# A change to a kernel

A Trainium2 kernel in Tile. Each change is traced through the code before it is run; then its result is given, and at the end why.

## The inputs

From the reference program:

~~~python
kernel_name = 'mk_seq_postln_d1_jaxref_r4_21fde0'
_drawn_inputs = setup_inputs
def setup_inputs(seed: int=0):
    np.random.seed(seed)
    _w = jnp.asarray
    def _L0_attn_setup():
        import jax, jax.numpy as jnp
        import numpy as np
        D_MODEL = 512
        NUM_HEADS = 16
        HEAD_DIM = D_MODEL // NUM_HEADS
        def _rotary(x, head_dim):
            T = x.shape[-2]
            pos = jnp.arange(T, dtype=jnp.float32)[:, None]
            dim = jnp.arange(head_dim // 2, dtype=jnp.float32)[None, :]
            angle = pos * (1.0 / jnp.power(10000.0, 2.0 * dim / head_dim))
            cos = jnp.cos(angle)
            sin = jnp.sin(angle)
            x1 = x[..., :head_dim // 2]
            x2 = x[..., head_dim // 2:]
            return jnp.concatenate([x1 * cos - x2 * sin, x2 * cos + x1 * sin], axis=-1)
        key = jax.random.key(seed)
        ks = jax.random.split(key, 9)
        B, T, D, H, HD = (2, 512, D_MODEL, NUM_HEADS, HEAD_DIM)
        s = 1.0 / np.sqrt(D)
        return {'x': jax.random.normal(ks[0], (B, T, D), jnp.float32), 'Wq': jax.random.normal(ks[1], (D, D), jnp.float32) * s, 'bq': jnp.zeros((D,), jnp.float32), 'Wk': jax.random.normal(ks[2], (D, HD), jnp.float32) * s, 'bk': jnp.zeros((HD,), jnp.float32), 'Wv': jax.random.normal(ks[3], (D, HD), jnp.float32) * s, 'bv': jnp.zeros((HD,), jnp.float32), 'Wo': jax.random.normal(ks[4], (D, D), jnp.float32) * s, 'bo': jnp.zeros((D,), jnp.float32)}
    _L0_attn_in = _L0_attn_setup()
    def _L0_ffn_setup():
        import jax, jax.numpy as jnp
        import numpy as np
        EPS = 1e-08
        def _quantize(w):
            gamma = jnp.mean(jnp.abs(w))
            return jnp.clip(jnp.round(w / (gamma + EPS)), -1.0, 1.0)
        def _bitlinear(x, w):
            return jnp.matmul(x, _quantize(w).T)
        key = jax.random.key(seed)
        k1, k2, k3, k4 = jax.random.split(key, 4)
        d, h = (512, 1408)
        x = jax.random.normal(k1, (4, 512, d), dtype=jnp.float32)
        w1 = jax.random.normal(k2, (h, d), dtype=jnp.float32)
        w2 = jax.random.normal(k3, (h, d), dtype=jnp.float32)
        w3 = jax.random.normal(k4, (d, h), dtype=jnp.float32)
        return {'x': x, 'w1': w1, 'w2': w2, 'w3': w3}
    _L0_ffn_in = _L0_ffn_setup()
    _d = {'L0_attn_x': _L0_attn_in['x'], 'L0_attn_Wq': _L0_attn_in['Wq'], 'L0_attn_bq': _L0_attn_in['bq'], 'L0_attn_Wk': _L0_attn_in['Wk'], 'L0_attn_bk': _L0_attn_in['bk'], 'L0_attn_Wv': _L0_attn_in['Wv'], 'L0_attn_bv': _L0_attn_in['bv'], 'L0_attn_Wo': _L0_attn_in['Wo'], 'L0_attn_bo': _L0_attn_in['bo'], 'L0_ffn_w1': _L0_ffn_in['w1'], 'L0_ffn_w2': _L0_ffn_in['w2'], 'L0_ffn_w3': _L0_ffn_in['w3']}
    _x0 = _d['L0_attn_x']
    _d['L0_attn_x'] = jax.random.normal(jax.random.fold_in(jax.random.key(seed), 1), (4, 512, 512), dtype=_x0.dtype)
    del _x0
    return _d
def setup_inputs(seed=0):
    import zlib
    import numpy as np
    out = dict(_drawn_inputs(seed))
    spreads = {'L0_attn_bq': (0.0, 0.553),
     'L0_attn_bk': (0.0, 0.764),
     'L0_attn_bv': (0.0, 0.1),
     'L0_attn_bo': (0.0, 0.1)}
    factors = {}
    for name, (base, spread) in spreads.items():
        noise = np.random.default_rng([zlib.crc32(name.encode()), seed]).standard_normal(out[name].shape)
        drawn = base * np.exp(spread * noise) if base else spread * noise
        out[name] = jnp.asarray(drawn.astype(out[name].dtype))
    for name, factor in factors.items():
        out[name] = (out[name] * factor).astype(out[name].dtype)
    return out
~~~

## The kernel

This version passes the check below.

~~~python
from contextlib import ExitStack
import concourse.bass as bass
import concourse.tile as tile
from concourse import mybir
from concourse.bass import ts
from concourse.masks import make_identity
from concourse._compat import with_exitstack
F32 = mybir.dt.float32
F32R = mybir.dt.float32r
BF16 = mybir.dt.bfloat16
AF = mybir.ActivationFunctionType
ALU = mybir.AluOpType
AX = mybir.AxisListType
PSUM = bass.MemoryType.PSUM
DRAM = bass.MemoryType.DRAM
P = 128
HD = 32
HALF = HD // 2
LN_EPS = 1e-5
Q_EPS = 1e-8
@with_exitstack
def postln_block(
    ctx: ExitStack,
    tc: tile.TileContext,
    x: bass.AP,
    xT: bass.AP,
    wq: bass.AP,
    bq: bass.AP,
    wkv: bass.AP,
    bkv: bass.AP,
    wo: bass.AP,
    bo: bass.AP,
    wf: bass.AP,
    cos: bass.AP,
    sin: bass.AP,
    out: bass.AP,
):
    nc = tc.nc
    B, T, D = x.shape
    NC = D // P
    NT = T // P
    NF = wf.shape[1]
    NG = P // HD
    SCALE = 1.0 / float(HD) ** 0.5
    W = 512
    const = ctx.enter_context(tc.tile_pool(name="const", bufs=1))
    small = ctx.enter_context(tc.tile_pool(name="small", bufs=2))
    work = ctx.enter_context(tc.tile_pool(name="work", bufs=2))
    xp = ctx.enter_context(tc.tile_pool(name="xp", bufs=8))
    hp = ctx.enter_context(tc.tile_pool(name="hp", bufs=12))
    wp = ctx.enter_context(tc.tile_pool(name="wp", bufs=4))
    esp = ctx.enter_context(tc.tile_pool(name="esp", bufs=6))
    dram = ctx.enter_context(tc.tile_pool(name="dram", bufs=1, space=DRAM))
    ps_sc = ctx.enter_context(tc.tile_pool(name="ps_sc", bufs=2, space=PSUM))
    ps_acc = ctx.enter_context(tc.tile_pool(name="ps_acc", bufs=1, space=PSUM))
    ps_mm = ctx.enter_context(tc.tile_pool(name="ps_mm", bufs=2, space=PSUM))
    pin = tc.keep_in_program_order
    def mm(out, lhsT, rhs, start, stop):
        tc.keep_in_program_order(nc.tensor.matmul(out, lhsT=lhsT, rhs=rhs, start=start, stop=stop))
    def transpose(out, in_, identity):
        tc.keep_in_program_order(nc.tensor.transpose(out, in_, identity))
    ident = const.tile([P, P], F32, name="ident")
    make_identity(nc, ident)
    ones = const.tile([P, P], F32, name="ones")
    nc.gpsimd.memset(ones, 1.0)
    ones_r = const.tile([P, P], F32R, name="ones_r")
    nc.gpsimd.memset(ones_r.bitcast(F32), 1.0)
    eps_t = const.tile([P, 1], F32, name="eps_t")
    nc.gpsimd.memset(eps_t, LN_EPS)
    wkv_sb = const.tile([P, NC, P], F32, name="wkv_sb")
    wq_sb = const.tile([P, NC, D], F32, name="wq_sb")
    wo_sb = const.tile([P, NC, D], F32, name="wo_sb")
    bq_sb = const.tile([P, NC], F32, name="bq_sb")
    bkv_sb = const.tile([P, 1], F32, name="bkv_sb")
    bo_sb = const.tile([P, D], F32, name="bo_sb")
    cos_sb = const.tile([P, T], F32, name="cos_sb")
    sin_sb = const.tile([P, T], F32, name="sin_sb")
    class Batch:
        pass
    batches = [Batch() for _ in range(B)]
    def load_xT(b):
        batches[b].xT = work.tile([P, NC, T], F32, tag="xT", name="xT", bufs=1)
        for c in range(NC):
            nc.sync.dma_start(out=batches[b].xT[:, c, :], in_=xT[b, :, c, :])
    nc.sync.dma_start(out=wkv_sb, in_=wkv.rearrange("(c p) m -> p c m", p=P))
    load_xT(0)
    nc.sync.dma_start(out=bkv_sb, in_=bkv)
    nc.sync.dma_start(out=bq_sb, in_=bq)
    nc.sync.dma_start(out=cos_sb, in_=cos)
    nc.sync.dma_start(out=sin_sb, in_=sin)
    for c in range(NC):
        nc.sync.dma_start(out=wq_sb[:, c, :], in_=wq[ts(c, P), :])
    kept = [[dram.tile([P, W], F32R, name=f"w{m}_{f}") for f in range(NF)] for m in range(3)]
    def quantized():
        jobs = [(m, last, f) for m in range(3) for last in (False, True) for f in range(NF)]
        raws, part, hi = {}, {}, {}
        def load(k):
            if k < len(jobs):
                m, _, f = jobs[k]
                raws[k] = wp.tile([P, W], F32, tag="wd", name="raw", bufs=6)
                nc.sync.dma_start(out=raws[k], in_=wf[m, f])
        AHEAD = 4
        for k in range(AHEAD):
            load(k)
        for k, (m, last, f) in enumerate(jobs):
            load(k + AHEAD)
            raw = raws.pop(k)
            if not last:
                if f == 0:
                    part[m] = small.tile([P, NF], F32, tag="part", name="part")
                junk = small.tile([P, W], BF16, tag="sgn", name="junk")
                pin(nc.scalar.activation(junk, raw, AF.Abs, accum_out=part[m][:, f : f + 1]))
                if f == NF - 1:
                    row = small.tile([P, 1], F32, tag="row", name="row")
                    nc.vector.tensor_reduce(row, part[m], AX.X, ALU.add)
                    pg = ps_mm.tile([P, 1], F32, tag="mm", name="pg")
                    mm(pg, ones, row, True, True)
                    gamma = small.tile([P, 1], F32, tag="gamma", name="gamma")
                    nc.vector.tensor_scalar(gamma, pg, 1.0 / (NF * W * P), Q_EPS, ALU.mult, ALU.add)
                    hi[m] = small.tile([P, 1], F32, tag="hi", name="hi")
                    nc.vector.tensor_scalar(hi[m], gamma, 0.5, None, ALU.mult)
            else:
                sgn = small.tile([P, W], BF16, tag="sgn", name="sgn")
                pin(nc.scalar.activation(sgn, raw, AF.Sign, bias=hi[m]))
                q = wp.tile([P, W], F32R, tag="wg", name="q")
                pin(nc.vector.scalar_tensor_tensor(q, raw, hi[m], sgn, ALU.is_gt, ALU.min))
                nc.sync.dma_start(out=kept[m][f].bitcast(F32), in_=q.bitcast(F32))
            yield
    swap = [(i + HALF) % HD for i in range(HD)]
    def rotated(outs, src, bias, r, n, pool):
        w = work.tile([P, T], F32, tag="rot_b", name="w")
        a = work.tile([P, T], F32, tag="rot_c", name="a", bufs=1)
        if pool:
            nc.gpsimd.tensor_tensor(a[0:n], r[0:n], cos_sb[0:n], ALU.mult)
        else:
            nc.vector.scalar_tensor_tensor(a[0:n], src[0:n], bias[0:n], cos_sb[0:n], ALU.add, ALU.mult)
        nc.vector.stream_shuffle(w[0:n], r[0:n], swap)
        nc.vector.tensor_tensor(w[0:n], w[0:n], sin_sb[0:n], ALU.mult)
        for out, rows in outs:
            nc.vector.tensor_tensor(out, a[rows], w[rows], ALU.add)
    def project_in(b):
        s = batches[b]
        n = P - HD
        pk = ps_mm.tile([P, T], F32, tag="mm", name="pk")
        for c in range(NC):
            mm(pk, wkv_sb[:, c, :], s.xT[:, c, :], c == 0, c == NC - 1)
            if c == 1:
                yield -1.8
        kv = work.tile([P, T], F32, tag="rot_a", name="kv")
        nc.scalar.activation(kv, pk, AF.Identity, bias=bkv_sb)
        s.kT = work.tile([P, T], F32, tag="kT", name="kT")
        rotated(
            [(s.kT[0:n], slice(0, n)), (s.kT[n:P], slice(0, HD))], pk, bkv_sb, kv, n, b == 0
        )
        yield 1.8
        s.qT = work.tile([P, NC, T], F32, tag="qT", name="qT")
        s.q_ready = 0
        for c in range(NC):
            pq = ps_mm.tile([P, T], F32, tag="mm", name="pq")
            for d in range(NC):
                mm(pq, wq_sb[:, d, ts(c, P)], s.xT[:, d, :], d == 0, d == NC - 1)
                if d == 1:
                    yield -1.8
            r = work.tile([P, T], F32, tag="rot_a", name="r")
            nc.scalar.activation(r, pq, AF.Identity, bias=bq_sb[:, c : c + 1])
            rotated(
                [(s.qT[:, c, :], slice(0, P))], pq, bq_sb[:, c : c + 1], r, P, b == 0
            )
            if c == 0:
                pv = ps_mm.tile([P, NT, HD], F32, tag="mm", name="pv")
                for t in range(NT):
                    transpose(pv[:, t, :], kv[n:P, ts(t, P)], ident[n:P, n:P])
                s.v = work.tile([P, NT, HD], F32, tag="v", name="v")
                nc.scalar.copy(s.v, pv)
            s.q_ready = c + 1
            yield 1.8
        if b + 1 < B:
            load_xT(b + 1)
    def maxima(b, c, t):
        s = batches[b]
        assert s.q_ready > c
        if t == 0:
            s.mx[c] = small.tile([P, NG, NT], F32, tag="mx", name="mx")
        for j in range(2):
            ps = ps_sc.tile([P, 2, T], F32, tag="sc", name="ps")
            for i in range(2):
                rows = ts(2 * j + i, HD)
                mm(ps[:, i, :], s.qT[rows, c, ts(t, P)], s.kT[rows, :], True, True)
            with tc.high_priority():
                nc.vector.tensor_reduce(s.mx[c][:, 2 * j : 2 * j + 2, t], ps, AX.X, ALU.max)
    def spread(b, c):
        s = batches[b]
        pm = ps_mm.tile([NG * NT, P], F32, tag="mm", name="pm")
        transpose(pm, s.mx[c].rearrange("p i t -> p (i t)"), ident)
        m = small.tile([NG * NT, 2, P], F32R, tag="m", name="m")
        mH, mL = m[:, 0, :], m[:, 1, :]
        nc.scalar.mul(mH, pm, -1.0)
        nc.vector.scalar_tensor_tensor(mL, pm, -1.0, mH.bitcast(F32), ALU.mult, ALU.subtract)
        s.negm[c] = work.tile([P, T], F32R, tag="negm", name="negm", bufs=3)
        rows = dram.tile([2, NG, T], F32, tag="rows", name="rows", bufs=3)
        nc.sync.dma_start(
            out=rows.rearrange("n i (t k) -> (i t) n k", k=P), in_=m.bitcast(F32)
        )
        for n in range(2):
            nc.sync.dma_start(
                out=s.negm[c].bitcast(F32).rearrange("(i r) k -> i r k", r=HD)[:, n],
                in_=rows[n],
            )
    def scores(b, c, t):
        s = batches[b]
        pss = []
        for j in range(2):
            ps = ps_sc.tile([P, 2, T], F32, tag="sc", name="ps")
            pss.append(ps)
            for i in range(2):
                rows = ts(2 * j + i, HD)
                mm(ps[:, i, :], s.kT[rows, ts(t, P)], s.qT[rows, c, :], True, False)
        for j, ps in enumerate(pss):
            for i in range(2):
                rows = slice(HD * (2 * j + i), HD * (2 * j + i) + 2)
                mm(ps[:, i, :], ones_r[rows, :], s.negm[c][rows, :], False, True)
        es = []
        for j, ps in enumerate(pss):
            e = esp.tile([P, 2, T], F32, tag="es", name="es")
            with tc.high_priority():
                nc.scalar.activation(e, ps, AF.Exp, scale=SCALE)
            es.append(e)
        if b > 0:
            if t == 0:
                s.first = es
            elif t == 1:
                s.total = [work.tile([P, 2, T], F32, tag=f"total{j}", name="total", bufs=1) for j in range(2)]
                for j in range(2):
                    nc.gpsimd.tensor_tensor(s.total[j], s.first[j], es[j], ALU.add)
            else:
                for j in range(2):
                    nc.gpsimd.tensor_tensor(s.total[j], s.total[j], es[j], ALU.add)
        return es
    def columns(out, left, right, start, stop):
        for i in range(NG):
            mm(out[ts(i, HD), :], left, right[i // 2][:, i % 2, :], start, stop)
    def weigh(b, c, t, es):
        s = batches[b]
        if t == 0:
            s.acc = ps_acc.tile([P, T], F32, tag="acc", name="acc")
            s.ctxT[c] = work.tile([P, T], F32, tag="ctxT", name="ctxT", bufs=6)
        columns(s.acc, s.v[:, t, :], es, t == 0, t == NT - 1)
        if b == 0:
            if t == 0:
                s.den = ps_acc.tile([P, T], F32, tag="den", name="den")
            columns(s.den, ones[:, 0:HD], es, t == 0, t == NT - 1)
        if t == NT - 1:
            nc.scalar.copy(s.ctxT[c], s.acc)
    def normalize(b, c):
        s = batches[b]
        if b > 0:
            s.den = ps_acc.tile([P, T], F32, tag="den", name="den")
            columns(s.den, ones[:, 0:HD], s.total, True, True)
        sums = work.tile([P, T], F32, tag="sums", name="sums", bufs=1)
        nc.scalar.copy(sums, s.den)
        flat = [dram.tile([NG, T], F32, tag=f"flat{i}", name="flat", bufs=3) for i in range(2)]
        nc.sync.dma_start(out=flat[0], in_=sums.rearrange("(i r) k -> i r k", r=HD)[:, 0])
        few = small.tile([P, NG * T // P], F32, tag="few", name="few")
        nc.sync.dma_start(out=few, in_=flat[0].rearrange("i (r j) -> (i r) j", r=HD))
        pin(nc.vector.reciprocal(few, few))
        nc.sync.dma_start(out=flat[1].rearrange("i (r j) -> (i r) j", r=HD), in_=few)
        rden = work.tile([P, T], F32, tag="rden", name="rden", bufs=1)
        for i in range(NG):
            nc.sync.dma_start(out=rden[ts(i, HD), :], in_=flat[1][i].partition_broadcast(HD))
        yield
        pin(nc.vector.tensor_tensor(s.ctxT[c], s.ctxT[c], rden, ALU.mult))
    def layernorm(hs, mv):
        rstd = small.tile([P, NT], F32, tag="rstd", name="rstd")
        nc.scalar.activation(rstd, mv[:, :, 1], AF.Sqrt, bias=eps_t)
        nc.vector.reciprocal(rstd, rstd)
        shift = small.tile([P, NT], F32, tag="shift", name="shift")
        nc.vector.scalar_tensor_tensor(shift, mv[:, :, 0], -1.0, rstd, ALU.mult, ALU.mult)
        for t, h in enumerate(hs):
            nc.scalar.activation(
                h, h, AF.Identity, bias=shift[:, t : t + 1], scale=rstd[:, t : t + 1]
            )
    def stats(h, mv, t):
        st = small.tile([P, 6], F32, tag="st", name="st", bufs=4)
        nc.vector.bn_stats(st, h)
        nc.vector.bn_aggr(mv[:, t, :], st)
    def load_x(b):
        batches[b].x = []
        for t in range(NT):
            xt = xp.tile([P, D], F32, tag="x", name="xt")
            nc.sync.dma_start(out=xt, in_=x[b, ts(t, P), :])
            nc.gpsimd.tensor_tensor(xt, xt, bo_sb, ALU.add)
            batches[b].x.append(xt)
    def project_out(b):
        s = batches[b]
        mv = small.tile([P, NT, 2], F32, tag="mv", name="mv")
        for t in range(NT):
            po = ps_mm.tile([P, D], F32, tag="mm", name="po")
            for c in range(NC):
                mm(po, s.ctxT[c][:, ts(t, P)], wo_sb[:, c, :], c == 0, c == NC - 1)
                if c == 1:
                    yield -1.8
            nc.vector.tensor_tensor(s.x[t], s.x[t], po, ALU.add)
            stats(s.x[t], mv, t)
            if t == NT - 1:
                layernorm(s.x, mv)
            yield 1.8
    def split(head, tail, whole):
        nc.scalar.copy(head, whole)
        nc.vector.tensor_tensor(tail, whole, head.bitcast(F32), ALU.subtract)
    def feed_forward(b):
        s = batches[b]
        y = [work.tile([P, NC, T], F32R, tag=f"y{i}", name=f"y{i}", bufs=1) for i in range(2)]
        for t in range(NT):
            pt = ps_mm.tile([P, NC, P], F32, tag="mm", name="pt")
            for c in range(NC):
                transpose(pt[:, c, :], s.x[t][:, ts(c, P)], ident)
            split(y[0][:, :, ts(t, P)], y[1][:, :, ts(t, P)], pt)
            yield 0.9
        mv = small.tile([P, NT, 2], F32, tag="mv2", name="mv2")
        half = (NF + 1) // 2
        for fs in (range(half), range(half, NF)):
            h = []
            for f in fs:
                ps = []
                for m in range(2):
                    w = wp.tile([P, NC, P], F32R, tag="wg", name="wg")
                    nc.sync.dma_start(
                        out=w.bitcast(F32).rearrange("p c m -> p (c m)"),
                        in_=kept[m][f].bitcast(F32),
                    )
                    g = ps_mm.tile([P, T], F32, tag="mm", name="gu")
                    for c in range(NC):
                        for i, part in enumerate(y):
                            mm(g, w[:, c, :], part[:, c, :], c == 0 and i == 0, c == NC - 1 and i == 1)
                    ps.append(g)
                    if m == 0:
                        th = work.tile([P, T], F32, tag="th", name="th")
                        nc.scalar.activation(th, g, AF.Tanh, scale=0.5)
                        yield 1.9
                hw = work.tile([P, T], F32, tag="hw", name="hw")
                nc.vector.scalar_tensor_tensor(hw, th, 1.0, ps[1], ALU.add, ALU.mult)
                parts = [hp.tile([P, T], F32R, tag="h", name=f"h{i}") for i in range(2)]
                split(*parts, hw)
                h.append(parts)
                yield 1.9
            w3 = []
            for f in fs:
                w = wp.tile([P, W], F32R, tag="wd", name="wd", bufs=6)
                nc.sync.dma_start(out=w.bitcast(F32), in_=kept[2][f].bitcast(F32))
                w3.append(w)
            for t in range(NT):
                po = ps_mm.tile([P, D], F32, tag="mm", name="po")
                for n, w in enumerate(w3):
                    for i in range(2):
                        mm(
                            po,
                            h[n][i][:, ts(t, P)],
                            w,
                            n == 0 and i == 0,
                            n == len(w3) - 1 and i == 1,
                        )
                nc.vector.scalar_tensor_tensor(s.x[t], po, 0.5, s.x[t], ALU.mult, ALU.add)
                if fs[0]:
                    stats(s.x[t], mv, t)
                    if t == NT - 1:
                        layernorm(s.x, mv)
                        for u in range(NT):
                            nc.sync.dma_start(out=out[b, ts(u, P), :], in_=s.x[u])
                yield 0.24 * 2 * len(w3)
    class Fill:
        def __init__(self):
            self.gens, self.first, self.due, self.open = [], [], 0.0, False
        def add(self, gen):
            self.gens.append(gen)
        def add_first(self, gen):
            self.first.append(gen)
        def one(self):
            if not self.open:
                self.gens, self.first = self.first + self.gens, []
            while self.gens:
                length = next(self.gens[0], None)
                if length is not None:
                    self.open = length < 0
                    return abs(length)
                self.gens.pop(0)
            return None
        def draw(self, us):
            self.due += us
            while self.due > 0.9:
                length = self.one()
                if length is None:
                    self.due = 0.0
                    break
                self.due -= length
    weights = quantized()
    def quantize(n=2):
        for _ in range(n):
            next(weights, None)
    for s in batches:
        s.negm, s.mx, s.ctxT = {}, {}, {}
    steps = [(b, c, t) for b in range(B) for c in range(NC) for t in range(NT)]
    LEAD = 6
    PER = NC * NT
    fill = Fill()
    fill.add(project_in(0))
    while not getattr(batches[0], "q_ready", 0):
        fill.one()
    nc.sync.dma_start(out=wo_sb, in_=wo.rearrange("(c p) m -> p c m", p=P))
    nc.sync.dma_start(out=bo_sb, in_=bo.partition_broadcast(P))
    fill.add(project_in(1))
    def find_maxima(n):
        if n >= len(steps):
            return
        b, c, t = steps[n]
        while batches[b].q_ready <= c:
            fill.one()
        maxima(*steps[n])
    for n in range(LEAD):
        find_maxima(n)
        quantize()
        fill.draw(1.8)
        if n == NT:
            spread(*steps[n - 1][:2])
    def feed(b):
        fill.add_first(project_out(b))
        fill.add(feed_forward(b))
    last = None
    late = []
    for n, (b, c, t) in enumerate(steps):
        if n % PER == 0:
            pace = 1.8 if b == 0 else (6.0 if b + 1 < B else 4.2)
        while late and n >= late[0][0]:
            late.pop(0)[1]()
        es = scores(b, c, t)
        if last is not None:
            weigh(*last)
        last = (b, c, t, es)
        if t == NT - 1:
            g = normalize(b, c)
            late.append((n + 2, lambda g=g: next(g)))
            late.append((n + 3, lambda g=g: next(g, None)))
            if c == NC - 1:
                late.append((n + 3, lambda b=b: feed(b)))
        if c == NC // 2 and t == 0:
            load_x(b)
        fill.draw(0.4 * pace)
        find_maxima(n + LEAD)
        quantize()
        fill.draw(0.6 * pace)
        m = n + LEAD
        if m % NT == 0 and m < len(steps) + 1:
            spread(*steps[m - 1][:2])
        if c == 0 and t == 0 and 0 < b < B - 1:
            fill.add_first(project_in(b + 1))
    weigh(*last)
    fill.draw(4.0)
    fill.draw(4.0)
    for when, do in late:
        fill.draw(4.0)
        do()
    while fill.one() is not None:
        pass
def kernel(
    L0_attn_x, L0_attn_Wq, L0_attn_bq, L0_attn_Wk, L0_attn_bk, L0_attn_Wv, L0_attn_bv,
    L0_attn_Wo, L0_attn_bo, L0_ffn_w1, L0_ffn_w2, L0_ffn_w3,
):
    import numpy as np
    import concourse.bacc as bacc
    from concourse.bass_utils import run_bass_kernel_spmd
    f32 = np.float32
    B, T, D = L0_attn_x.shape
    F = L0_ffn_w1.shape[0]
    NC, NF = D // P, F // P
    pos = np.arange(T, dtype=f32)[:, None]
    dim = np.arange(HALF, dtype=f32)[None, :]
    angle = pos * (f32(1.0) / np.power(f32(10000.0), f32(2.0) * dim / f32(HD)))
    c, s = np.cos(angle).T, np.sin(angle).T
    cos = np.tile(np.concatenate([c, c]), (P // HD, 1))
    sin = np.tile(np.concatenate([-s, s]), (P // HD, 1))
    def tiles(w):
        return np.asarray(w).reshape(NF, P, NC, P).transpose(0, 3, 2, 1).reshape(NF, P, D)
    wk, wv = np.asarray(L0_attn_Wk), np.asarray(L0_attn_Wv)
    bk, bv = np.asarray(L0_attn_bk), np.asarray(L0_attn_bv)
    ins = {
        "x": L0_attn_x,
        "xT": np.asarray(L0_attn_x).reshape(B, T, NC, P).transpose(0, 3, 2, 1),
        "wq": L0_attn_Wq,
        "bq": np.asarray(L0_attn_bq).reshape(-1, P).T,
        "wkv": np.concatenate([wk, wk, wk, wv], axis=1),
        "bkv": np.concatenate([bk, bk, bk, bv])[:, None],
        "wo": L0_attn_Wo,
        "bo": L0_attn_bo,
        "wf": np.stack(
            [tiles(L0_ffn_w1), tiles(L0_ffn_w2), np.asarray(L0_ffn_w3).T.reshape(NF, P, D)]
        ),
        "cos": cos,
        "sin": sin,
    }
    nc = bacc.Bacc("TRN2", target_bir_lowering=False, num_devices=1)
    arrays, args = {}, []
    for name, a in ins.items():
        a = np.ascontiguousarray(a)
        arrays[f"in_{name}"] = a
        args.append(
            nc.dram_tensor(f"in_{name}", a.shape, mybir.dt.from_np(a.dtype), kind="ExternalInput").ap()
        )
    args.append(nc.dram_tensor("out_0", L0_attn_x.shape, F32, kind="ExternalOutput").ap())
    with tile.TileContext(nc) as tc:
        postln_block(tc, *args)
    r = run_bass_kernel_spmd(nc, [arrays], core_ids=[0])
    return r.results[0]["out_0"]
~~~

## The check

Each version is built for the chip and then run in the instruction-level simulator with its race detector on. The run must end, and the outputs must be finite and agree with the reference within bounds. A version can fail by a data race, a semaphore race, a deadlock, NaN or inf, wrong values, a read of memory that it has not written, or a refusal by the build. The simulator fills memory that was never written with NaN and refuses most reads of bytes that still belong to an earlier tile. Tile gives a tile its slot at its first write; tiles of one tag take their slots in the order in which the code first writes them, while other ready work may be reordered; a deadlock over slots is found when the kernel is built. The race detector takes semaphore waits and drains, with what follows from them, as order. Queue order serves between TensorE's matmuls and transposes, except in the row-tile case below; on another engine it does not order a compute instruction's write after an earlier compute instruction's read, whatever the distance. It also counts as data races, when nothing orders them, two engines on one PSUM bank and 32-partition quadrant, reads included; two matmuls from different row tiles of one tiling mode into one bank and quadrant; and two Pool instructions in which different Q7 cores both read or both write the same 16 partitions, the cores being counted from each operand's start partition. A wait on an engine's compute instruction covers its earlier compute instructions. Most reads of SBUF or PSUM bytes last written under another tensor's name are refused, padding included.

## Change 1, to the kernel above

~~~diff
--- before.py
+++ after.py
@@ -47,7 +47,7 @@
     small = ctx.enter_context(tc.tile_pool(name="small", bufs=2))
     work = ctx.enter_context(tc.tile_pool(name="work", bufs=2))
     xp = ctx.enter_context(tc.tile_pool(name="xp", bufs=8))
-    hp = ctx.enter_context(tc.tile_pool(name="hp", bufs=12))
+    hp = ctx.enter_context(tc.tile_pool(name="hp", bufs=8))
     wp = ctx.enter_context(tc.tile_pool(name="wp", bufs=4))
     esp = ctx.enter_context(tc.tile_pool(name="esp", bufs=6))
     dram = ctx.enter_context(tc.tile_pool(name="dram", bufs=1, space=DRAM))
@@ -57,6 +57,8 @@
     pin = tc.keep_in_program_order
     def mm(out, lhsT, rhs, start, stop):
         tc.keep_in_program_order(nc.tensor.matmul(out, lhsT=lhsT, rhs=rhs, start=start, stop=stop))
+    def move(out, in_):
+        pin(nc.sync.dma_start(out=out, in_=in_))
     def transpose(out, in_, identity):
         tc.keep_in_program_order(nc.tensor.transpose(out, in_, identity))
     ident = const.tile([P, P], F32, name="ident")
@@ -81,15 +83,15 @@
     def load_xT(b):
         batches[b].xT = work.tile([P, NC, T], F32, tag="xT", name="xT", bufs=1)
         for c in range(NC):
-            nc.sync.dma_start(out=batches[b].xT[:, c, :], in_=xT[b, :, c, :])
-    nc.sync.dma_start(out=wkv_sb, in_=wkv.rearrange("(c p) m -> p c m", p=P))
+            move(batches[b].xT[:, c, :], xT[b, :, c, :])
+    move(wkv_sb, wkv.rearrange("(c p) m -> p c m", p=P))
     load_xT(0)
-    nc.sync.dma_start(out=bkv_sb, in_=bkv)
-    nc.sync.dma_start(out=bq_sb, in_=bq)
-    nc.sync.dma_start(out=cos_sb, in_=cos)
-    nc.sync.dma_start(out=sin_sb, in_=sin)
+    move(bkv_sb, bkv)
+    move(bq_sb, bq)
+    move(cos_sb, cos)
+    move(sin_sb, sin)
     for c in range(NC):
-        nc.sync.dma_start(out=wq_sb[:, c, :], in_=wq[ts(c, P), :])
+        move(wq_sb[:, c, :], wq[ts(c, P), :])
     kept = [[dram.tile([P, W], F32R, name=f"w{m}_{f}") for f in range(NF)] for m in range(3)]
     def quantized():
         jobs = [(m, last, f) for m in range(3) for last in (False, True) for f in range(NF)]
@@ -97,9 +99,9 @@
         def load(k):
             if k < len(jobs):
                 m, _, f = jobs[k]
-                raws[k] = wp.tile([P, W], F32, tag="wd", name="raw", bufs=6)
-                nc.sync.dma_start(out=raws[k], in_=wf[m, f])
-        AHEAD = 4
+                raws[k] = wp.tile([P, W], F32, tag="wd", name="raw", bufs=5)
+                nc.gpsimd.dma_start(out=raws[k], in_=wf[m, f])
+        AHEAD = 3
         for k in range(AHEAD):
             load(k)
         for k, (m, last, f) in enumerate(jobs):
@@ -124,7 +126,7 @@
                 pin(nc.scalar.activation(sgn, raw, AF.Sign, bias=hi[m]))
                 q = wp.tile([P, W], F32R, tag="wg", name="q")
                 pin(nc.vector.scalar_tensor_tensor(q, raw, hi[m], sgn, ALU.is_gt, ALU.min))
-                nc.sync.dma_start(out=kept[m][f].bitcast(F32), in_=q.bitcast(F32))
+                nc.gpsimd.dma_start(out=kept[m][f].bitcast(F32), in_=q.bitcast(F32))
             yield
     swap = [(i + HALF) % HD for i in range(HD)]
     def rotated(outs, src, bias, r, n, pool):
@@ -148,14 +150,15 @@
                 yield -1.8
         kv = work.tile([P, T], F32, tag="rot_a", name="kv")
         nc.scalar.activation(kv, pk, AF.Identity, bias=bkv_sb)
-        s.kT = work.tile([P, T], F32, tag="kT", name="kT")
+        s.kT = work.tile([P, T], F32, tag="kT", name="kT", bufs=3)
         rotated(
             [(s.kT[0:n], slice(0, n)), (s.kT[n:P], slice(0, HD))], pk, bkv_sb, kv, n, b == 0
         )
         yield 1.8
-        s.qT = work.tile([P, NC, T], F32, tag="qT", name="qT")
-        s.q_ready = 0
+        s.qT = []
         for c in range(NC):
+            while 2 * NC + 2 <= b * NC + c and now - NT * (b * NC + c - 2 * NC - 2) < NT:
+                yield 0
             pq = ps_mm.tile([P, T], F32, tag="mm", name="pq")
             for d in range(NC):
                 mm(pq, wq_sb[:, d, ts(c, P)], s.xT[:, d, :], d == 0, d == NC - 1)
@@ -163,29 +166,28 @@
                     yield -1.8
             r = work.tile([P, T], F32, tag="rot_a", name="r")
             nc.scalar.activation(r, pq, AF.Identity, bias=bq_sb[:, c : c + 1])
+            s.qT.append(work.tile([P, T], F32, tag="qT", name="qT", bufs=10))
             rotated(
-                [(s.qT[:, c, :], slice(0, P))], pq, bq_sb[:, c : c + 1], r, P, b == 0
+                [(s.qT[c], slice(0, P))], pq, bq_sb[:, c : c + 1], r, P, b == 0
             )
             if c == 0:
                 pv = ps_mm.tile([P, NT, HD], F32, tag="mm", name="pv")
                 for t in range(NT):
                     transpose(pv[:, t, :], kv[n:P, ts(t, P)], ident[n:P, n:P])
-                s.v = work.tile([P, NT, HD], F32, tag="v", name="v")
+                s.v = work.tile([P, NT, HD], F32, tag="v", name="v", bufs=3)
                 nc.scalar.copy(s.v, pv)
-            s.q_ready = c + 1
             yield 1.8
         if b + 1 < B:
             load_xT(b + 1)
     def maxima(b, c, t):
         s = batches[b]
-        assert s.q_ready > c
         if t == 0:
             s.mx[c] = small.tile([P, NG, NT], F32, tag="mx", name="mx")
         for j in range(2):
             ps = ps_sc.tile([P, 2, T], F32, tag="sc", name="ps")
             for i in range(2):
                 rows = ts(2 * j + i, HD)
-                mm(ps[:, i, :], s.qT[rows, c, ts(t, P)], s.kT[rows, :], True, True)
+                mm(ps[:, i, :], s.qT[c][rows, ts(t, P)], s.kT[rows, :], True, True)
             with tc.high_priority():
                 nc.vector.tensor_reduce(s.mx[c][:, 2 * j : 2 * j + 2, t], ps, AX.X, ALU.max)
     def spread(b, c):
@@ -197,15 +199,13 @@
         nc.scalar.mul(mH, pm, -1.0)
         nc.vector.scalar_tensor_tensor(mL, pm, -1.0, mH.bitcast(F32), ALU.mult, ALU.subtract)
         s.negm[c] = work.tile([P, T], F32R, tag="negm", name="negm", bufs=3)
+        yield
         rows = dram.tile([2, NG, T], F32, tag="rows", name="rows", bufs=3)
-        nc.sync.dma_start(
-            out=rows.rearrange("n i (t k) -> (i t) n k", k=P), in_=m.bitcast(F32)
-        )
+        move(rows.rearrange("n i (t k) -> (i t) n k", k=P), m.bitcast(F32))
+        yield
         for n in range(2):
-            nc.sync.dma_start(
-                out=s.negm[c].bitcast(F32).rearrange("(i r) k -> i r k", r=HD)[:, n],
-                in_=rows[n],
-            )
+            move(s.negm[c].bitcast(F32).rearrange("(i r) k -> i r k", r=HD)[:, n], rows[n])
+        yield
     def scores(b, c, t):
         s = batches[b]
         pss = []
@@ -214,7 +214,7 @@
             pss.append(ps)
             for i in range(2):
                 rows = ts(2 * j + i, HD)
-                mm(ps[:, i, :], s.kT[rows, ts(t, P)], s.qT[rows, c, :], True, False)
+                mm(ps[:, i, :], s.kT[rows, ts(t, P)], s.qT[c][rows, :], True, False)
         for j, ps in enumerate(pss):
             for i in range(2):
                 rows = slice(HD * (2 * j + i), HD * (2 * j + i) + 2)
@@ -258,17 +258,22 @@
             columns(s.den, ones[:, 0:HD], s.total, True, True)
         sums = work.tile([P, T], F32, tag="sums", name="sums", bufs=1)
         nc.scalar.copy(sums, s.den)
+        yield
         flat = [dram.tile([NG, T], F32, tag=f"flat{i}", name="flat", bufs=3) for i in range(2)]
-        nc.sync.dma_start(out=flat[0], in_=sums.rearrange("(i r) k -> i r k", r=HD)[:, 0])
+        move(flat[0], sums.rearrange("(i r) k -> i r k", r=HD)[:, 0])
+        yield
         few = small.tile([P, NG * T // P], F32, tag="few", name="few")
-        nc.sync.dma_start(out=few, in_=flat[0].rearrange("i (r j) -> (i r) j", r=HD))
+        move(few, flat[0].rearrange("i (r j) -> (i r) j", r=HD))
+        yield
         pin(nc.vector.reciprocal(few, few))
-        nc.sync.dma_start(out=flat[1].rearrange("i (r j) -> (i r) j", r=HD), in_=few)
+        move(flat[1].rearrange("i (r j) -> (i r) j", r=HD), few)
+        yield
         rden = work.tile([P, T], F32, tag="rden", name="rden", bufs=1)
         for i in range(NG):
-            nc.sync.dma_start(out=rden[ts(i, HD), :], in_=flat[1][i].partition_broadcast(HD))
+            move(rden[ts(i, HD), :], flat[1][i].partition_broadcast(HD))
         yield
         pin(nc.vector.tensor_tensor(s.ctxT[c], s.ctxT[c], rden, ALU.mult))
+        yield
     def layernorm(hs, mv):
         rstd = small.tile([P, NT], F32, tag="rstd", name="rstd")
         nc.scalar.activation(rstd, mv[:, :, 1], AF.Sqrt, bias=eps_t)
@@ -287,9 +292,17 @@
         batches[b].x = []
         for t in range(NT):
             xt = xp.tile([P, D], F32, tag="x", name="xt")
-            nc.sync.dma_start(out=xt, in_=x[b, ts(t, P), :])
+            move(xt, x[b, ts(t, P), :])
             nc.gpsimd.tensor_tensor(xt, xt, bo_sb, ALU.add)
             batches[b].x.append(xt)
+    def split(head, tail, whole):
+        nc.scalar.copy(head, whole)
+        nc.vector.tensor_tensor(tail, whole, head.bitcast(F32), ALU.subtract)
+    def load_weight(m, f):
+        tag, bufs = ("wd", 5) if m == 2 else ("wg", 4)
+        w = wp.tile([P, W], F32R, tag=tag, name=tag, bufs=bufs)
+        move(w.bitcast(F32), kept[m][f].bitcast(F32))
+        return w
     def project_out(b):
         s = batches[b]
         mv = small.tile([P, NT, 2], F32, tag="mv", name="mv")
@@ -304,50 +317,49 @@
             if t == NT - 1:
                 layernorm(s.x, mv)
             yield 1.8
-    def split(head, tail, whole):
-        nc.scalar.copy(head, whole)
-        nc.vector.tensor_tensor(tail, whole, head.bitcast(F32), ALU.subtract)
-    def feed_forward(b):
-        s = batches[b]
-        y = [work.tile([P, NC, T], F32R, tag=f"y{i}", name=f"y{i}", bufs=1) for i in range(2)]
+        ready = slot + 2
+        while slot < ready or (b and not batches[b - 1].y_done):
+            yield 0
+        s.y = [work.tile([P, NC, T], F32R, tag=f"y{i}", name=f"y{i}", bufs=1) for i in range(2)]
+        s.y_done = False
         for t in range(NT):
             pt = ps_mm.tile([P, NC, P], F32, tag="mm", name="pt")
             for c in range(NC):
                 transpose(pt[:, c, :], s.x[t][:, ts(c, P)], ident)
-            split(y[0][:, :, ts(t, P)], y[1][:, :, ts(t, P)], pt)
+            split(s.y[0][:, :, ts(t, P)], s.y[1][:, :, ts(t, P)], pt)
             yield 0.9
+        s.w = [load_weight(m, 0) for m in range(2)] + [load_weight(0, 1)]
+        fill.add(feed_forward(b))
+    def feed_forward(b):
+        s = batches[b]
         mv = small.tile([P, NT, 2], F32, tag="mv2", name="mv2")
-        half = (NF + 1) // 2
-        for fs in (range(half), range(half, NF)):
-            h = []
+        after = [(m, f) for f in range(NF) for m in range(2)][3:]
+        for first in range(0, NF, 4):
+            fs = range(first, min(first + 4, NF))
+            h, w3 = [], []
             for f in fs:
                 ps = []
                 for m in range(2):
-                    w = wp.tile([P, NC, P], F32R, tag="wg", name="wg")
-                    nc.sync.dma_start(
-                        out=w.bitcast(F32).rearrange("p c m -> p (c m)"),
-                        in_=kept[m][f].bitcast(F32),
-                    )
+                    w = s.w.pop(0).rearrange("p (c m) -> p c m", c=NC)
+                    if after:
+                        s.w.append(load_weight(*after.pop(0)))
                     g = ps_mm.tile([P, T], F32, tag="mm", name="gu")
                     for c in range(NC):
-                        for i, part in enumerate(y):
+                        for i, part in enumerate(s.y):
                             mm(g, w[:, c, :], part[:, c, :], c == 0 and i == 0, c == NC - 1 and i == 1)
                     ps.append(g)
                     if m == 0:
                         th = work.tile([P, T], F32, tag="th", name="th")
                         nc.scalar.activation(th, g, AF.Tanh, scale=0.5)
                         yield 1.9
+                w3.append(load_weight(2, f))
                 hw = work.tile([P, T], F32, tag="hw", name="hw")
                 nc.vector.scalar_tensor_tensor(hw, th, 1.0, ps[1], ALU.add, ALU.mult)
                 parts = [hp.tile([P, T], F32R, tag="h", name=f"h{i}") for i in range(2)]
                 split(*parts, hw)
                 h.append(parts)
+                s.y_done = f == NF - 1
                 yield 1.9
-            w3 = []
-            for f in fs:
-                w = wp.tile([P, W], F32R, tag="wd", name="wd", bufs=6)
-                nc.sync.dma_start(out=w.bitcast(F32), in_=kept[2][f].bitcast(F32))
-                w3.append(w)
             for t in range(NT):
                 po = ps_mm.tile([P, D], F32, tag="mm", name="po")
                 for n, w in enumerate(w3):
@@ -360,106 +372,111 @@
                             n == len(w3) - 1 and i == 1,
                         )
                 nc.vector.scalar_tensor_tensor(s.x[t], po, 0.5, s.x[t], ALU.mult, ALU.add)
-                if fs[0]:
+                if fs[-1] == NF - 1:
                     stats(s.x[t], mv, t)
                     if t == NT - 1:
                         layernorm(s.x, mv)
-                        for u in range(NT):
-                            nc.sync.dma_start(out=out[b, ts(u, P), :], in_=s.x[u])
                 yield 0.24 * 2 * len(w3)
+        for t in range(NT):
+            move(out[b, ts(t, P), :], s.x[t])
     class Fill:
         def __init__(self):
-            self.gens, self.first, self.due, self.open = [], [], 0.0, False
+            self.gens, self.urgent, self.due, self.turn, self.open = [], [], 0.0, True, None
         def add(self, gen):
             self.gens.append(gen)
-        def add_first(self, gen):
-            self.first.append(gen)
+        def next_of(self, gens):
+            while gens:
+                length = next(gens[0], None)
+                if length is not None:
+                    self.open = gens if length < 0 else None
+                    return abs(length)
+                gens.pop(0)
+            return None
         def one(self):
-            if not self.open:
-                self.gens, self.first = self.first + self.gens, []
-            while self.gens:
-                length = next(self.gens[0], None)
-                if length is not None:
-                    self.open = length < 0
-                    return abs(length)
-                self.gens.pop(0)
-            return None
+            if self.open is not None:
+                return self.next_of(self.open)
+            kinds = (self.urgent, self.gens) if self.turn else (self.gens, self.urgent)
+            for gens in kinds:
+                length = self.next_of(gens)
+                if length:
+                    self.turn = gens is self.gens
+                    return length
+            return 0
         def draw(self, us):
             self.due += us
             while self.due > 0.9:
                 length = self.one()
-                if length is None:
+                if not length:
                     self.due = 0.0
                     break
                 self.due -= length
+    fill = Fill()
     weights = quantized()
-    def quantize(n=2):
+    def quantize(n):
         for _ in range(n):
             next(weights, None)
     for s in batches:
-        s.negm, s.mx, s.ctxT = {}, {}, {}
+        s.negm, s.mx, s.ctxT, s.qT = {}, {}, {}, []
     steps = [(b, c, t) for b in range(B) for c in range(NC) for t in range(NT)]
     LEAD = 6
     PER = NC * NT
-    fill = Fill()
-    fill.add(project_in(0))
-    while not getattr(batches[0], "q_ready", 0):
-        fill.one()
-    nc.sync.dma_start(out=wo_sb, in_=wo.rearrange("(c p) m -> p c m", p=P))
-    nc.sync.dma_start(out=bo_sb, in_=bo.partition_broadcast(P))
-    fill.add(project_in(1))
+    late = []
+    slot = 0
+    now = 0
+    def next_slot(us):
+        nonlocal slot
+        slot += 1
+        for entry in list(late):
+            if slot >= entry[0] and next(entry[1], "end") == "end":
+                late.remove(entry)
+        fill.draw(us)
     def find_maxima(n):
         if n >= len(steps):
             return
         b, c, t = steps[n]
-        while batches[b].q_ready <= c:
+        while len(batches[b].qT) <= c:
             fill.one()
-        maxima(*steps[n])
+        maxima(b, c, t)
+        if t == NT - 1:
+            late.append((slot + 1, spread(b, c)))
+    def feed(b):
+        fill.urgent.append(project_out(b))
+        yield
+    fill.add(project_in(0))
+    while not batches[0].qT:
+        fill.one()
+    for b in range(1, B):
+        fill.add(project_in(b))
     for n in range(LEAD):
         find_maxima(n)
-        quantize()
-        fill.draw(1.8)
-        if n == NT:
-            spread(*steps[n - 1][:2])
-    def feed(b):
-        fill.add_first(project_out(b))
-        fill.add(feed_forward(b))
+        quantize(2)
+        next_slot(3.0)
+        if n == 0:
+            move(wo_sb, wo.rearrange("(c p) m -> p c m", p=P))
+            move(bo_sb, bo.partition_broadcast(P))
     last = None
-    late = []
     for n, (b, c, t) in enumerate(steps):
-        if n % PER == 0:
-            pace = 1.8 if b == 0 else (6.0 if b + 1 < B else 4.2)
-        while late and n >= late[0][0]:
-            late.pop(0)[1]()
+        now = n
+        pace = (1.8, 4.2, 4.8)[min(b, 2)]
         es = scores(b, c, t)
         if last is not None:
             weigh(*last)
         last = (b, c, t, es)
         if t == NT - 1:
-            g = normalize(b, c)
-            late.append((n + 2, lambda g=g: next(g)))
-            late.append((n + 3, lambda g=g: next(g, None)))
+            begin = slot + (4 if b else 3)
+            late.append((begin, normalize(b, c)))
             if c == NC - 1:
-                late.append((n + 3, lambda b=b: feed(b)))
-        if c == NC // 2 and t == 0:
-            load_x(b)
-        fill.draw(0.4 * pace)
+                late.append((begin + 6, feed(b)))
+                load_x(b)
+        next_slot(0.4 * pace if b else 0)
         find_maxima(n + LEAD)
-        quantize()
-        fill.draw(0.6 * pace)
-        m = n + LEAD
-        if m % NT == 0 and m < len(steps) + 1:
-            spread(*steps[m - 1][:2])
-        if c == 0 and t == 0 and 0 < b < B - 1:
-            fill.add_first(project_in(b + 1))
+        quantize(4)
+        next_slot(0.6 * pace if b else pace)
     weigh(*last)
-    fill.draw(4.0)
-    fill.draw(4.0)
-    for when, do in late:
-        fill.draw(4.0)
-        do()
-    while fill.one() is not None:
-        pass
+    while late:
+        next_slot(4.0)
+    while fill.gens or fill.urgent:
+        next_slot(4.0)
 def kernel(
     L0_attn_x, L0_attn_Wq, L0_attn_bq, L0_attn_Wk, L0_attn_bk, L0_attn_Wv, L0_attn_bv,
     L0_attn_Wo, L0_attn_bo, L0_ffn_w1, L0_ffn_w2, L0_ffn_w3,
~~~

### Trace

1. Hunks in order.
- `hp` goes from 12 to 8 slots. `move` is a pinned sync DMA and replaces most plain loads.
- `raw` uses tag `wd` with 5 slots, `AHEAD = 3`, and its DMAs and the `kept` stores go to gpsimd.
- `kT` and `v` get 3 slots. `qT` becomes a list of [P,T] tiles with 10 slots, guarded by `now`.
- `maxima` and `scores` index `s.qT[c]`. `spread` and `normalize` become staged generators.
- `load_weight` prefetches `wg`/`wd`. The `y` split moves to `project_out`, gated by `y_done` and `slot`.
- `feed_forward` runs groups of 4, 4 and 3; output moves come at its end.
- `Fill` has two lists. Main loop: slots, `late`, `load_x` at the last step of a batch, four quantize jobs per step.

2. Space, per partition.
- `hp` loses 8 KiB and `wd` 2 KiB.
- `kT` gains 2, `v` 0.5, and `qT` goes from 16 to 20.
- Net is 3.5 KiB less. PSUM stays 4+2+2 banks.

3. Names and scope. `slot`, `now` and `fill` are closure variables.
- `fill.one()` first runs after `slot = 0` and `now = 0`, so each is bound when a generator reads it.
- `batches[b - 1].y_done` is read by `project_out(b)`. The urgent list is FIFO, so `project_out(b-1)` has already set it.

4. Is `kept` written before it is read?
- There are 66 jobs: 12 in the lead, then 4 per step, so they finish at n=13.
- The first `load_weight` follows `project_out(0)`, after n=19. Both sides name the same DRAM tile, so the dependency is tracked across queues.
- Raw tiles: k..k+3 are live, four of five slots.

5. Can `kT`, `v` or `qT` take a slot whose old reader is written later? That would matter: PE order is pinned, and a blocked `kT` write would hold `rot_c` and then `ps_mm`.
- `qT` tile g reuses g-10, last read by scores step 4(g-10)+3. The guard requires now ≥ 4(g-9), and scores of that step precede the draws.
- `kT(3)` reuses `kT(0)`, read through step 15, and sits before any guard for b=3. Only pacing protects it.

6. Pacing by hand. Each `project_in` has ten yields of 1.8; four are consumed before the lead.
- The lead draws 18.0, and each step n≤15 draws 1.8. Calls made by the end of step n are ceil((17.1+1.8(n+1))/1.8) = n+11.
- At n=15 that is 26 calls, reaching yield 30, exactly the end of `project_in(2)`.
- Yield 31 falls in n=16, after `scores` of 16 and `weigh` of 15. So every reader of `kT(0)` and `v(0)` is already written.
- `find_maxima` never forces extra calls: at n=14 it needs g=5, already present. This suspicion closes, with no step to spare.

7. `spread`. The maxima with t=3 of group g are at n=4g-3. The stages run in that step's second slot and in both slots of 4g-2. `scores` reads `negm` at 4g. For group 0 the stages fall in lead iterations 3, 4 and 5.
- `negm` reuse of g-3: last read 4g-9, closed. Written rows (2 per 32) match `slice(HD*..., +2)`.

8. `normalize`.
- For b=0, `begin = slot + 3` is the first slot of the next step, after `weigh(*last)` and before the next `den` allocation at n+2.
- For b>0, slot+4 is the second slot of n+1. `s.total` is replaced at n+2, and the columns are already written.
- The multiply is at begin+5, `feed` at begin+6. At n=63 `while late` supplies the remaining slots after the last weigh.

9. Is a pinned sync load placed before the output move that frees its slot? `xp` has 8 slots. `load_x(2)` at n=47 needs the x(0) outputs and `load_x(3)` at n=63 needs x(1). A late output would close a cycle on the sync queue.
- Step 18 ends blocked at g=14. `project_out(0)` is fed at n=19 slot one. Interleaving gives g=14 at n=20, `project_out(0)` matmuls done at n=23, g=15 at n=24, splits at n=25. `feed_forward(0)` starts at n=26.
- `feed_forward` costs 22·1.9 + 4·(1.92+1.92+1.44) = 62.9. `project_out(1)` enters at n=35 slot two and costs 18 with splits.
- The sum is near 81 after n=26. Supply is 25.2 through n=31, then 4.8 a step, so x(0) outputs come about n=43, before 47.
- `feed_forward(1)` then adds 62.9 plus 18 for `project_out(2)`, near 162. Supply at the start of n=63 is 25.2+31·4.8=174. The outputs come near n=61. This closes with about two steps.

10. Other reuse.
- `ctxT` has 6 slots: group 6 written at n=28 reuses group 0, read by n=23; group 10 at n=44 reuses group 4, read by about n=40; group 14 at n=60 reuses group 8, read near n=56.
- `y`: split(b) waits for `y_done` of b-1, set after that batch's last gate matmuls are written.
- `hp`: one group uses at most 8. The next group's first write follows all `po` matmuls of the last one.
- `wd`: four live of five; generators in `gens` run one after another.
- `wg`: one popped tile, two waiting and one new make four. The next load reuses a tile whose matmuls are already written. After `y_done` the list `s.w` is empty, so three new loads fit.

11. `ps_mm` has two slots. An open `pq` or `po` leaves one for `pm`, `pg` or the rest, each drained by ACT or DVE work needing nothing later. `g` of m=0 is read by Tanh before the yield.
- A negative yield sets `self.open`, so a second generator cannot start a half group.

12. Values and order.
- Weight order starts (0,0),(1,0),(0,1); `[3:]` continues at (1,1). Stats run only when `fs[-1] == NF - 1`.
- The Trainium skill's DMA page says two DMAs on one queue are not ordered by it. The `rows`, `flat` and `few` chains rest on tile dependencies, not on pinning.
- gpsimd DMAs are plain same-dtype copies, legal there.

13. Termination. `yield 0` lets the other list run. g=15 needs only now ≥ 24, long before its maxima at n=54. The final loop advances `slot`, so `ready` is met.

14. Weighing: the riskiest places are `kT(3)` at n=16 and `load_x(3)` at n=63. Both depend on the fill arithmetic; the counts in steps 6 and 9 close them, through `next_slot(0.6 * pace if b else pace)`. No race or unwritten read was found. The forecast is a pass, with remaining risk in a slot deadlock.

Verdict before the run: it passes the check (chance of passing: 85 in 100).

### Result

The version passed the check. It also gave the right result on a Trainium2 chip.

## Why change 1 passed

A near version deadlocked:

~~~text
DeadlockException: Deadlock detected!
Tile xt_3069 (needed by I-3070, InstDMACopy from kernel.py::61) is waiting for a slot of tag 'x' of pool 'xp' (bufs=8); all of that tag's slots are held by xt_1234, xt_1237, xt_1240, xt_1243, xt_1997, xt_2000, xt_2003, xt_2006.
If the tiles on a line above must be live at the same time, raise bufs= for their tag or give some of them another tag.
  line 528, in kernel: with tile.TileContext(nc) as tc:
~~~

From that version to this one (the hunks that bear on the fault; 5 others are left out):

~~~diff
--- before.py
+++ after.py
@@ -444,12 +442,10 @@
     def feed(b):
         fill.urgent.append(project_out(b))
-        if b + 3 < B:
-            fill.add(project_in(b + 3))
         yield
     fill.add(project_in(0))
     while not batches[0].qT:
         fill.one()
-    fill.add(project_in(1))
-    fill.add(project_in(2))
+    for b in range(1, B):
+        fill.add(project_in(b))
     for n in range(LEAD):
         find_maxima(n)
@@ -461,5 +457,6 @@
     last = None
     for n, (b, c, t) in enumerate(steps):
-        pace = (1.8, 3.2, 5.0, 5.0)[min(b, 3)]
+        now = n
+        pace = (1.8, 4.2, 4.8)[min(b, 2)]
         es = scores(b, c, t)
         if last is not None:
@@ -467,9 +464,9 @@
         last = (b, c, t, es)
         if t == NT - 1:
-            late.append((slot + 4, normalize(b, c)))
+            begin = slot + (4 if b else 3)
+            late.append((begin, normalize(b, c)))
             if c == NC - 1:
-                late.append((slot + 10, feed(b)))
-        if c == NC - 1 and t == 0:
-            load_x(b)
+                late.append((begin + 6, feed(b)))
+                load_x(b)
         next_slot(0.4 * pace if b else 0)
         find_maxima(n + LEAD)
~~~

The place where the near version failed is the `xp` pool: eight slots, four per batch. `load_x(b)` uses pinned sync DMAs, and the moves `move(out[b, ts(t, P), :], s.x[t])` that last read the old tiles are pinned on the same queue. The rule comes from the code plus the stated slot order: batch b-2's output moves must be written before `load_x(b)`, or load and output wait on each other.

The near version's message shows a new `xt` with all eight slots held by two earlier groups of four. Likely this is batch 2 against batches 0 and 1; the message does not name the batches. There `load_x(b)` ran at `c == NC - 1 and t == 0`, n=44 for batch 2. Pace was 3.2 in batch 1, and `feed` queued `project_in(b + 3)`, 18 of fill, ahead of `feed_forward`. By count, batch 0's outputs then fall past n=44.

Here `load_x(b)` stands under `if c == NC - 1:` inside `t == NT - 1`, n=47 and n=63. Every `project_in` is queued early and pace is `(1.8, 4.2, 4.8)`. Outputs of batches 0 and 1 are written near n=43 and n=61. No run isolates one of these edits. Nothing but this arithmetic keeps the order.

The trace in hindsight. Step 9 decided it: it named the `xp` slots, the pinned sync queue and the output moves, the same tag the near version's message names. Its sums recount: 62.9 per `feed_forward`, 18 per `project_out`, 25.2+31·4.8=174 against about 162.

Step 6 is false in "with no step to spare". `kT(3)` is first written on the call that reaches yield 32, in the second slot of n=16. Its last conflicting reader, `scores` of step 15, is written at the start of n=15, before that step's draws. So one step is spare.

The pass settles the slot-deadlock doubt of step 14 for this build. The "near n=61" margin stays an estimate; no run prints it.

To carry over. When loads and the stores that free their slots are pinned on one queue and paced by a work budget, count for each reuse the step that writes the old tile's last store and the step that writes the new load.
